# A change to a kernel

A Trainium2 kernel in raw Bass. Each change is traced through the code before it is run; then its result is given, and at the end why.

## The inputs

The reference program's inputs, by name, type and shape:

~~~text
L0_attn_x: float32 [2, 2048, 256]
L0_attn_ln1_w: float32 [256]
L0_attn_ln1_b: float32 [256]
L0_attn_q_w: float32 [64, 256]
L0_attn_q_b: float32 [64]
L0_attn_k_w: float32 [64, 256]
L0_attn_k_b: float32 [64]
L0_attn_v_w: float32 [256, 256]
L0_attn_v_b: float32 [256]
L0_attn_o_w: float32 [256, 256]
L0_attn_o_b: float32 [256]
L0_attn_ln2_w: float32 [256]
L0_attn_ln2_b: float32 [256]
L0_attn_f1_w: float32 [1024, 256]
L0_attn_f1_b: float32 [1024]
L0_attn_f2_w: float32 [256, 1024]
L0_attn_f2_b: float32 [256]
L0_ffn_gate_w: float32 [8, 256]
L0_ffn_w1: float32 [8, 1024, 256]
L0_ffn_b1: float32 [8, 1024]
L0_ffn_w2: float32 [8, 256, 1024]
L0_ffn_b2: float32 [8, 256]
L0_c: float32 [2, 256]
L0_wmod: float32 [256, 1536]
~~~

## The kernel

This version passes the check below. Parts that the changes do not touch are left out, as marked.

~~~python
from contextlib import ExitStack
import numpy as np
import concourse.bass as bass
from concourse import mybir
F32 = mybir.dt.float32
F32R = mybir.dt.float32r
BF16 = mybir.dt.bfloat16
I32 = mybir.dt.int32
U32 = mybir.dt.uint32
ALU = mybir.AluOpType
ACT = mybir.ActivationFunctionType
AX_X = mybir.AxisListType.X
# ... lines 13 to 20 stand in the diff
    B, N, D = x.shape
    KD = D // P
    H = f1.shape[-1]
    MH = H // P
    E = w1.shape[0]
    T = B * N
    TT = 2
    NT = B * TT
    GB = TT * P
    GW = NT * P
    NG = N // GB
# ... lines 32 to 34 left out
    ROW = D + 8
# ... lines 36 to 39 left out
    with ExitStack() as ctx:
# ... lines 41 to 47 left out
        def sb_over(name, shape, under, off=0):
            return nc.alloc_sbuf_tensor_at(name, shape, F32, offset=at[under] + off)
# ... lines 50 to 57 left out
        down_hi = [sb(f"down_hi{s}", [P, MH, D], F32R) for s in (0, 1)]
        down_lo = [sb_marked(f"down_lo{s}", [P, MH, D], F32R) for s in (0, 1)]
        FFN = 1
# ... lines 61 to 63 left out
        mod = sb("mod", [P, B, 6, D])
        SA, CA, GA, SB_, CB, GATE_B = range(6)
        b2_all = mod[:, :, 0:4, :]
        ob_bc = sb("ob_bc", [P, D])
        f2b_bc = sb("f2b_bc", [P, D])
# ... lines 69 to 84 left out
        neg_half = sb("neg_half", [P, NT])
        xa = sb("xa", [P, NT, D])
        hob = sb("hob", [P, NT, D])
        xn1 = sb("xn1", [P, NT, D])
# ... lines 89 to 93 left out
        elu = sb_marked("elu", [P, GW])
# ... lines 95 to 99 left out
        h2 = sb("h2", [P, NT, D])
        xn2 = sb("xn2", [P, NT, D])
        res = sb("res", [P, NT, D])
        x2 = sb("x2", [P, NT, D])
        h3 = sb("h3", [P, NT, ROW])
# ... lines 105 to 109 left out
        mv = [sb(f"mv{n}", [P, NT, 2]) for n in range(4)]
        neg_mean = [sb(f"neg_mean{n}", [P, NT]) for n in range(4)]
        shift = [sb(f"shift{n}", [P, NT]) for n in range(4)]
        ve = [sb(f"ve{n}", [P, NT]) for n in range(4)]
        rstd = [sb(f"rstd{n}", [P, NT]) for n in range(4)]
# ... lines 115 to 144 left out
        y = xn1[:, 0:THREE, :]
        R_RING = MH
        r_ring = sb_over("r_ring", [P, R_RING, THREE * P], "elu")
        r_hi = act_hi[:, :, 0:THREE * P]
        r_lo = act_lo[:, :, 0:THREE * P]
        rt_hi = xt1_hi[:, :, 0:THREE * P]
# ... lines 151 to 157 stand in the diff
        wvo_raw = hob[:, 0:2, :]
        rep = sb_over("rep", [P, 8, P], "xt2_hi")
        cvec = sb("cvec", [P, KD, B])
        csig = sb("csig", [P, KD, B])
        TP = [bank("tp0"), bank("tp1")]
        AT = [bank("at0"), bank("at1"), bank("at2")]
        FF = [bank("ff0"), bank("ff1")]
        YP = bank("yp")
        mod_bank = [TP[0], TP[1], FF[0], FF[1], FF[0], FF[1]]
        F1B = slice(D + 8, D + 8 + MH)
        down_bank = [FF[0], FF[1], AT[0], YP]
# ... lines 169 to 175 left out
            return s[name]
        for name in """ld_c ld_mod ld_mod_rest ld_vec ld_attn ld_ffn ld_first ld_rows consts mod_w mod_c silu_e silu_rep mod_mm mod_copied mod_ready
                prep_vec wvo_mm wvo_raw_ready wprep ffn_bias ffn_bias_mm bias_ready first_hi first_set pool_step dve_step
# ... lines 179 to 190 stand in the diff
        half_rows_bank = [TP, FF]
# ... lines 192 to 199 stand in the diff
            return src.rearrange("b (g t p) d -> b g p t d", t=TT, p=P)[b, g]
        def bc(ap, shape):
            return ap.broadcast_to(shape)
# ... lines 203 to 220 left out
        def _(sp):
# ... lines 222 to 224 left out
            for b in range(B):
                sp.dma_start(xa[:, TT * b:TT * b + TT, :], group_of(x, b, 0)).then_inc(s["x_loaded"], 16)
# ... lines 227 to 235 left out
            sp.dma_start(f1b[:], f1_b).then_inc(s["ld_ffn"], 16)
            sp.dma_start(raw_down[:], f2.rearrange("(m p) n -> p m n", p=P)).then_inc(s["ld_ffn"], 16)
            sp.dma_start(f2b_bc[:], f2_b.partition_broadcast(P)).then_inc(s["ld_ffn"], 16)
# ... lines 239 to 245 stand in the diff
                for b in range(B):
                    sp.dma_start(xa[:, TT * b:TT * b + TT, :], group_of(x, b, n)).then_inc(s["x_loaded"], 16)
# ... lines 248 to 254 stand in the diff
                    sp.dma_start(group_of(out, b, f), x2[:, TT * b:TT * b + TT, :]).then_inc(s["x2_stored"], 16)
            load_x(1)
            sp.wait_ge(s["wprep"], 4)
            load_residual(0)
# ... lines 259 to 264 left out
            load_residual(1)
            with sp.Fori(2, NG - 1) as i:
# ... lines 267 to 274 stand in the diff
            for e in range(E):
                sp.dma_start(b2_all[:, e // 4, e % 4, :], b2[e].partition_broadcast(P)).then_inc(s["b2_loaded"], 16)
# ... lines 277 to 281 left out
            sp.wait_ge(s["scattered"], 32 * NT * NG - 32 * TT)
            sp.wait_ge(s["scattered_too"], 32 * TT)
# ... lines 284 to 306 left out
        def _(pe):
# ... lines 308 to 387 left out
                transpose_group(h3, half_rows_bank[b], "t3_done", tiles)
# ... lines 389 to 411 left out
            def ffn_up(f, chunks, first=False):
                for m in chunks:
                    if m < 2:
                        if not first:
                            pe.wait_ge(s["ff2_read"], f * NT - NT + m + 1)
                    else:
                        pe.wait_ge(s["gelu_done"], f * MH + m - 1)
                    hid = slice(P * m, P * m + P)
                    product(FF[m % 2][:], lambda k: (up_hi[FFN][:, k, hid], up_lo[FFN][:, k, hid]),
                            lambda k: (xt2_hi[:, k, :], xt2_lo[:, k, :]), KD).then_inc(s["ff1_done"], 1)
            def ffn_down(f, tiles):
                for t in tiles:
                    if t < 2:
                        pe.wait_ge(s["gelu_done"], f * MH + MH - 1 + t)
                    tok = slice(P * t, P * t + P)
                    for m in range(MH):
                        if t == 0:
                            pe.wait_ge(s["act_split"], f * MH + m + 1)
                        first, last = m == 0, m == MH - 1
                        dst = down_bank[t][:, 0:D]
                        pe.matmul(dst, act_hi[:, m, tok], down_hi[FFN][:, m, :], start=first, stop=False)
                        pe.matmul(dst, act_hi[:, m, tok], down_lo[FFN][:, m, :], start=False, stop=False)
                        done = pe.matmul(dst, act_lo[:, m, tok], down_hi[FFN][:, m, :], start=False, stop=last)
                    done.then_inc(s["ff2_done"], 1)
            def keys_back(a):
                pe.wait_ge(s["qk_ready"], a + 1)
# ... lines 438 to 454 left out
            def attend(a):
                pe.wait_ge(s["kt_copied"], a + 1)
                for b, t, dst in ((0, 0, AT[0]), (0, 1, AT[1]), (1, 0, AT[2]), (1, 1, TP[0])):
# ... lines 458 to 462 left out
                    pe.matmul(dst[:, 0:DV], qk[:, q0:q0 + P], state[:, b, :], start=False, stop=True) \
                        .then_inc(s["av_done"], 1)
            def carry(a, b):
# ... lines 466 to 468 left out
                last.then_inc(s["kv_done"], 1)
            def iteration(i, A, F, G, NEXT, first=False):
                if F:
                    pe.wait_ge(s["t2_hi"], (i - 1) * KD + KD)
                    pe.wait_ge(s["t2_lo"], (i - 1) * KD + KD)
# ... lines 474 to 476 left out
                if A:
                    if G:
                        pe.wait_ge(s["ff2_read"], (i - 2) * NT + 3)
                    queries_keys(i)
                    values(i)
                if F:
                    ffn_up(i - 1, range(1, 2), first=not G)
                if first:
                    ffn_bias()
                if A:
# ... lines 487 to 507 stand in the diff
                    ffn_down(i - 1, (0,))
                if A:
                    if G:
                        pe.wait_ge(s["pos_ready"], i - 1)
                    carry(i, 1)
                if F:
                    ffn_down(i - 1, (1,))
                    if A:
                        pe.wait_ge(s["h2_ready"], i + 1)
# ... lines 517 to 547 left out
            pe.drain().then_inc(s["phase1_over"], 1)
# ... lines 549 to 562 left out
            def expert_up(u, width, w):
# ... lines 564 to 566 left out
                for m in range(MH):
                    pe.wait_ge(s["relu_done"], u * MH + width * max(0, m - len(banks) + 1))
# ... lines 569 to 574 left out
            def expert_down(u, width, w):
                pe.wait_ge(s["y_ready"], u)
                for t in range(width):
                    for m in range(MH):
                        if t == 0:
                            pe.wait_ge(s["r_split"], u * MH + width * (m + 1))
                        dst = y_bank[t][:, 0:D]
# ... lines 582 to 594 left out
            pe.wait_ge(s["phase1_over"], 5)
# ... lines 596 to 603 left out
        def _(act):
            steps = [0]
            def step(ins):
                steps[0] += 1
                ins.then_inc(s["act_step"], 1)
                act.wait_ge(s["act_step"], steps[0])
# ... lines 610 to 612 left out
            act.activation(csig[:], cvec[:], ACT.Exp, scale=-1.0).then_inc(s["silu_e"], 1)
            def normed(kind, n, src, dst):
                act.wait_ge(s[SHIFTED[kind]], n + 1)
                for t in range(NT):
                    last = act.activation(dst[:, t, 0:D], src[:, t, 0:D], ACT.Identity, bias=shift[kind][:, t:t + 1],
                                          scale=rstd[kind][:, t:t + 1])
# ... lines 619 to 644 stand in the diff
                for k in range(KD):
                    act.wait_ge(s["t3_done"], g * KD + k + 1)
                    act.activation(h3t[:, k, cols], half_rows_bank[b][k][:, cols], ACT.Copy).then_inc(s["t3_copied"], 1)
            def last_exp(b):
# ... lines 649 to 659 stand in the diff
                act.activation(up_hi[FFN][:, k, :], raw_up[:, k, :], ACT.Identity,
                               scale=vec[:, LN2W.start + k:LN2W.start + k + 1]).then_inc(s["ffn_bias"], 1)
            def mod_copies(n):
                for b in range(B):
                    act.wait_ge(s["mod_mm"], 2 * n + b + 1)
                    act.activation(mod[:, b, 2 * n:2 * n + 2, :].rearrange("p j d -> p (j d)"), mod_bank[2 * n + b][:],
                                   ACT.Copy).then_inc(s["mod_copied"], 1)
# ... lines 667 to 670 left out
            def head(hi, banks, done, sem_out, base):
                for k in range(KD):
                    act.wait_ge(s[done], base + k + 1)
                    act.activation(hi[:, k, :], banks[k][:], ACT.Copy).then_inc(s[sem_out], 1)
            def gelu(f, chunks):
                for m in chunks:
                    act.wait_ge(s["ff1_done"], f * MH + m + 1)
                    act.wait_ge(s["act_split"], f * MH + max(0, m - RING + 1))
                    act.activation(gelu_ring[:, m % RING, :], FF[m % 2][:], ACT.Gelu, bias=f1b[:, m:m + 1])
                    act.activation(act_hi[:, m, :], FF[m % 2][:], ACT.Gelu, bias=f1b[:, m:m + 1]) \
                        .then_inc(s["gelu_done"], 1)
            def iteration(i, A, F, G, NEXT, first=False):
# ... lines 683 to 690 stand in the diff
                if first:
                    down_heads()
# ... lines 693 to 700 stand in the diff
                    act.wait_ge(s["kt_done"], i + 1)
                    act.wait_ge(s["kv_done"], i * B)
                    act.activation(kt[:], AT[0][:].rearrange("p (t n) -> p t n", t=NT), ACT.Copy) \
                        .then_inc(s["kt_copied"], 1)
                if F:
# ... lines 706 to 729 stand in the diff
            norm_h(0)
            mod_copies(1)
            iteration(0, True, False, False, True, first=True)
            act.wait_ge(s["bias_ready"], 8)
            iteration(1, True, True, False, True)
            with act.Fori(2, NG - 1) as i:
# ... lines 736 to 744 stand in the diff
            act.drain().then_inc(s["phase1_over"], 1)
            act.wait_ge(s["table_ready"], 1)
# ... lines 747 to 749 left out
            act.wait_ge(s["phase1_over"], 5)
# ... lines 751 to 754 left out
            def expert_tile(u, width):
                if width == THREE:
                    act.wait_ge(s["rt_done"], u + THREE)
                    act.activation(rt_hi[:, :, TWO * P:THREE * P], TP[1][:, 0:KD * P].rearrange("p (k n) -> p k n", k=KD),
                                   ACT.Copy).then_inc(s["rt_hi_done"], 1)
                act.wait_ge(s["l2_done"], u)
                banks = up_bank[width]
                for m in range(MH):
                    src = banks[m % len(banks)][:, 0:P * width]
                    act.wait_ge(s["l1_done"], u * MH + width * (m + 1))
                    if m == 0:
                        act.wait_ge(s["r_split"], u * MH)
# ... lines 767 to 771 left out
            with act.Fori(0, E // 2) as pair:
                for w in (0, 1):
# ... lines 774 to 776 left out
                    act.activation(up_hi[1 - w][:], raw_up[:], ACT.Copy).then_inc(s["up_hi_ready"], 1)
                    act.wait_ge(s["relu_done"], units * MH)
# ... lines 779 to 784 left out
        def _(dve):
            steps = [0]
            base = [0]
            def step(ins, n=1):
                steps[0] += n
                ins.then_inc(s["dve_step"], n)
            def settle():
                dve.wait_ge(s["dve_step"], base[0] + steps[0])
# ... lines 793 to 813 left out
            for k in range(KD):
                for b in range(B):
                    V.tensor_scalar(rep[:, B * k + b, :], ones[:], csig[:, k, b:b + 1], None, ALU.mult) \
                        .then_inc(s["silu_rep"], 1)
            dve.wait_ge(s["ld_vec"], 16 * 5)
            for n, src in enumerate((LN1B, VB)):
# ... lines 820 to 826 stand in the diff
                alone(dve)
# ... lines 828 to 864 stand in the diff
                for b in range(B):
                    part = rows_[:, TT * b:TT * b + TT, 0:D]
                    last = V.tensor_tensor(part, part, mod[:, b, shift_row:shift_row + 1, :].broadcast_to([P, TT, D]),
# ... lines 868 to 873 stand in the diff
                V.tensor_scalar(mod[:, b, CA, :], mod_bank[b][:, D:2 * D], 1.0, None, ALU.add).then_inc(s["mod_ready"], 1)
            def floor_gate(row, scratch, done):
                g = mod[:, :, row, :]
                step(V.tensor_scalar(scratch, g, 0.0, 2.0, ALU.is_ge, ALU.mult))
                settle()
                step(V.tensor_scalar(scratch, scratch, 1.0, None, ALU.subtract))
                settle()
                step(V.tensor_tensor(g, g, scratch, ALU.mult))
                settle()
# ... lines 883 to 889 stand in the diff
                step(V.tensor_scalar(elu[:, P * k:P * k + P], wqk_raw[:, k, :],
                                     vec[:, LN1W.start + k:LN1W.start + k + 1], None, ALU.mult))
            settle()
            ewqk = elu[:, 0:KD * P].rearrange("p (k n) -> p k n", k=KD)
            V.tensor_copy(wqk_hi[:], ewqk).then_inc(s["wprep"], 1)
            dve.wait_ge(s["wprep"], 1)
            V.tensor_tensor(wqk_lo[:], ewqk, wqk_hi[:].bitcast(F32), ALU.subtract).then_inc(s["wprep"], 1)
# ... lines 897 to 902 left out
            V.tensor_copy(wvo_hi[:], h2[:, 0:2, :]).then_inc(s["wprep"], 1)
            dve.wait_ge(s["wprep"], 3)
            V.tensor_tensor(wvo_lo[:], h2[:, 0:2, :], wvo_hi[:].bitcast(F32), ALU.subtract).then_inc(s["wprep"], 1)
# ... lines 906 to 911 left out
            V.tensor_scalar(qkb[:, 1:2], qkb[:, 0:1], 1.0, None, ALU.add).then_inc(s["wprep"], 1)
# ... lines 913 to 932 left out
            def elu_min(a):
                dve.wait_ge(s["qk_done"], a + 1)
                V.tensor_scalar(elu[:], AT[0][:], qkb[:, 0:1], 0.0, ALU.add, ALU.min).then_inc(s["elu_min"], 1)
            def elu_max(a):
                dve.wait_ge(s["elu_exp"], a + 1)
                dve.wait_ge(s["av_done"], a * NT)
                step(V.scalar_tensor_tensor(qk[:], AT[0][:], qkb[:, 1:2], elu[:], ALU.add, ALU.max))
                settle()
                V.tensor_copy(kz[0:NF, :], qk[NF:P, :]).then_inc(s["qk_ready"], 1)
            def values_out(a):
                dve.wait_ge(s["kv_done"], a * B)
                for b in range(B):
                    dve.wait_ge(s["v_done"], a * B + b + 1)
                    V.tensor_tensor(val[:, TT * b:TT * b + TT, 0:D], AT[1 + b][:].rearrange("p (t n) -> p t n", t=TT),
                                    bvo_bc[:, None, :].broadcast_to([P, TT, D]), ALU.add).then_inc(s["v_ready"], 1)
            def split_act(f, chunks):
                for m in chunks:
                    dve.wait_ge(s["gelu_done"], f * MH + m + 1)
                    V.tensor_tensor(act_lo[:, m, :], gelu_ring[:, m % RING, :], act_hi[:, m, :].bitcast(F32),
                                    ALU.subtract).then_inc(s["act_split"], 1)
            def best_two(g, bank_=YP, tiles=WHOLE):
# ... lines 954 to 963 left out
                V.tensor_tensor(gap[:, tiles], top[:, tiles, 1], top[:, tiles, 0], ALU.subtract).then_inc(s["gap_ready"], 1)
# ... lines 965 to 977 left out
            def gate_weights(g, tiles=WHOLE):
# ... lines 979 to 983 left out
                V.tensor_copy(h3[:, tiles, META + 2], e2p1[:, tiles]).then_inc(s["weights_ready"], 1)
# ... lines 985 to 1009 left out
            def mask(a):
                for b in range(B):
                    dve.wait_ge(s["s_done"], a * B + b + 1)
                    V.tensor_tensor(probs[:, b, :], AT[1 + b][:, 0:3 * P], causal[:], ALU.mult).then_inc(s["masked"], 1)
# ... lines 1014 to 1019 stand in the diff
                settle()
                step(V.reciprocal(rden[:], rden[:]))
                settle()
                for t, bk in enumerate((AT[0], AT[1], AT[2], TP[0])):
                    last = V.scalar_tensor_tensor(h2[:, t, :], bk[:, 0:D], rden[:, t:t + 1], hob[:, t, :],
                                                  ALU.mult, ALU.add)
                last.then_inc(s["h2_ready"], 1)
            def carry_state(a, b):
                dve.wait_ge(s["kv_done"], a * B + b + 1)
# ... lines 1029 to 1036 stand in the diff
                for t in range(NT - 1):
# ... lines 1038 to 1047 stand in the diff
                if G:
                    tile_out(i - 2, NT - 1)
                if A:
                    rest(xt1_hi, xt1_lo, TP, "t1_hi", "t1_lo", i)
                if G:
# ... lines 1053 to 1074 stand in the diff
                    dve.wait_ge(s["mod_copied"], 4)
                    step(V.tensor_scalar(mod[:, :, CB, :], mod[:, :, CB, :], 1.0, None, ALU.add))
                    floor_gate(GATE_B, gb_bc[:], "mod_ready")
# ... lines 1078 to 1096 stand in the diff
                    split_act(i - 1, range(5, 6))
                if A:
                    attended(i)
                if F:
                    split_act(i - 1, range(6, 7))
                if G:
                    slots_of(i - 2)
                if F:
                    split_act(i - 1, range(7, 8))
                if A:
                    stats_2(i)
                    carry_state(i, 0)
# ... lines 1109 to 1114 stand in the diff
                if first:
                    down_rests(range(4))
                    dve.wait_ge(s["bias_ready"], 8)
                if F and A:
                    ffn_out(i - 1)
            iteration(0, True, False, False, True, first=True)
# ... lines 1121 to 1126 left out
            base[0] = (NG - 4) * DVE_ROUND
            iteration(NG - 1, True, True, True, False)
            iteration(NG, False, True, True, False)
            last = NG - 1
            dve.wait_ge(s["x2_stored"], last * 32)
# ... lines 1132 to 1144 stand in the diff
                    last_modulate(1)
                slots_of(HALVES[b][0], half_bank[b], HALVES[b][1])
                gate_weights(*HALVES[b])
            step(V.tensor_tensor(cnt_f[:, COUNT, :], next_slot[:], slot_base[:], ALU.subtract))
# ... lines 1149 to 1179 left out
            dve.drain().then_inc(s["phase1_over"], 1)
            dve.wait_ge(s["table_ready"], 1)
            dve.wait_ge(s["phase1_over"], 5)
            dve.wait_ge(s["b2_loaded"], 16 * E)
            def rows_rest(u):
                dve.wait_ge(s["rt_hi_done"], u + TWO)
                V.tensor_tensor(rt_lo[:, :, 0:TWO * P], TP[0][:].rearrange("p (k n) -> p k n", k=KD),
                                rt_hi[:, :, 0:TWO * P].bitcast(F32), ALU.subtract).then_inc(s["rt_lo_done"], TWO)
# ... lines 1188 to 1190 left out
            def third_rest(u):
                dve.wait_ge(s["rt_hi_done"], u + THREE)
                V.tensor_tensor(rt_lo[:, :, TWO * P:THREE * P], TP[1][:, 0:KD * P].rearrange("p (k n) -> p k n", k=KD),
                                rt_hi[:, :, TWO * P:THREE * P].bitcast(F32), ALU.subtract).then_inc(s["rt_lo_done"], 1)
            def expert_tile(e, u, width, pairs):
# ... lines 1196 to 1202 left out
                for m in range(MH):
                    dve.wait_ge(s["relu_done"], u * MH + width * (m + 1))
                    V.tensor_tensor(r_lo[:, m, 0:P * width], r_ring[:, m, 0:P * width],
                                    r_hi[:, m, 0:P * width].bitcast(F32), ALU.subtract).then_inc(s["r_split"], width)
# ... lines 1207 to 1220 left out
                for t in range(width):
# ... lines 1222 to 1224 left out
                    V.scalar_tensor_tensor(y[:, t, :], y[:, t, :], w_row[:, t:t + 1], g_row[:, t, :],
                                           ALU.mult, ALU.mult).then_inc(s["y_ready"], 1)
# ... lines 1227 to 1256 left out
        def _(pool):
            G_ = nc.gpsimd
            steps = [0]
            base = [0]
            def step(ins):
                steps[0] += 1
                ins.then_inc(s["pool_step"], 1)
            def settle():
                pool.wait_ge(s["pool_step"], base[0] + steps[0])
# ... lines 1266 to 1285 left out
            for t in range(TWO):
                G_.memset(pad_rows[:, t, META + 4:META + 5], float(T)).then_inc(s["pads_ready"], 1)
            step(G_.iota(skip_u[:], pattern=[[0, 1]], base=T, channel_multiplier=0))
            settle()
            G_.memset(e2[:], 0.0).then_inc(s["pads_ready"], 1)
            pool.drain().then_inc(s["consts"], 1)
            def power(kind, n):
                pool.wait_ge(s[NORMED[kind]], n * B)
                pool.wait_ge(s[VE[kind]], n * 2 + 2)
                step(G_.tensor_tensor(rstd[kind][:], ve[kind][:], neg_half[:], ALU.pow))
# ... lines 1296 to 1313 stand in the diff
                G_.tensor_tensor(hob[:], xa[:], ob_bc[:, None, :].broadcast_to([P, NT, D]), ALU.add) \
                    .then_inc(s["hob_ready"], 1)
            def scatter(g, tiles=WHOLE, done="scattered"):
# ... lines 1317 to 1319 left out
                for t in range(tiles.start, tiles.stop):
                    for c_ in range(2):
# ... lines 1322 to 1348 stand in the diff
                    power(NORM_2, i)
                if NEXT and not first:
                    power(NORM_1, i + 1)
                if NEXT:
                    h_plus_ob(i + 1)
# ... lines 1354 to 1361 stand in the diff
            pool.wait_ge(s["ld_ffn"], 16 * 6)
            pool.wait_ge(s["wprep"], 6)
            iteration(0, True, False, False, True, first=True)
# ... lines 1365 to 1368 left out
            with pool.Fori(2, NG - 1) as i:
                base[0] = (i - 2) * POOL_ROUND
                iteration(i, True, True, True, True)
            assert steps[0] - start == POOL_ROUND, steps[0] - start
            base[0] = (NG - 4) * POOL_ROUND
            iteration(NG - 1, True, True, True, False)
# ... lines 1375 to 1386 stand in the diff
            pool.wait_ge(s["act_split"], NG * MH)
            load_down(1)
            last_power(1)
            scatter(*HALVES[0])
# ... lines 1391 to 1393 left out
            pool.drain().then_inc(s["phase1_over"], 2)
            pool.wait_ge(s["phase1_over"], 5)
            pool.wait_ge(s["table_ready"], 1)
            def sum_rows(u, width):
                for t in range(width):
                    pool.wait_ge(s["y_ready"], u + t + 1)
                    alone(pool)
                    G_.indirect_dma_start(out.rearrange("b n d -> (b n) d"),
                                          bass.IndirectOffsetOnAxis(ap=tok_u[:, t:t + 1], axis=0),
                                          y[:, t, :], None, bounds_check=T - 1, oob_is_err=False,
                                          compute_op=ALU.add).then_inc(s["summed"], 16)
            pool.wait_ge(s["x2_stored"], 16 * B * NG)
            for t in range(2):
                G_.indirect_dma_start(out.rearrange("b n d -> (b n) d"),
                                      bass.IndirectOffsetOnAxis(ap=skip_u[:, 0:1], axis=0),
                                      pad_rows[:, t, 0:D], None, bounds_check=T - 1, oob_is_err=False,
                                      compute_op=ALU.add).then_inc(s["summed"], 16)
            pool.wait_ge(s["first_set"], 2)
            G_.memset(e2[:], 0.0).then_inc(s["down_ready"], 1)
            with pool.Fori(0, E // 2) as pair:
                for w in (0, 1):
# ... lines 1415 to 1419 left out
                    for n in range(DOWN_HEADS):
# ... lines 1421 to 1424 left out
                        part = slice(MH // DOWN_HEADS * n, MH // DOWN_HEADS * (n + 1))
                        G_.tensor_copy(down_hi[1 - w][:, part, :], raw_down[:, part, :]).then_inc(s["down_hi_ready"], 1)
# ... lines 1427 to 1476 left out
~~~

## The check

Each version is built for the chip and then run in the instruction-level simulator with its race detector on. The run must end, and the outputs must be finite and agree with the reference within bounds. A version can fail by a data race, a semaphore race, a deadlock, NaN or inf, wrong values, a read of memory that it has not written, or a refusal by the build. The simulator fills memory that was never written with NaN and refuses most reads of bytes that still belong to an earlier tile. The race detector takes semaphore waits and drains, with what follows from them, as order. Queue order serves between TensorE's matmuls and transposes, except in the row-tile case below; on another engine it does not order a compute instruction's write after an earlier compute instruction's read, whatever the distance. It also counts as data races, when nothing orders them, two engines on one PSUM bank and 32-partition quadrant, reads included; two matmuls from different row tiles of one tiling mode into one bank and quadrant; and two Pool instructions in which different Q7 cores both read or both write the same 16 partitions, the cores being counted from each operand's start partition. A wait on an engine's compute instruction covers its earlier compute instructions. Most reads of SBUF or PSUM bytes last written under another tensor's name are refused, padding included.

## Change 1, to the kernel above

~~~diff
--- before.py
+++ after.py
@@ -13,8 +13,8 @@
 P = 128
 LN_EPS = 1e-5
 ATTN_EPS = 1e-6
-DVE_ROUND = 67
-POOL_ROUND = 9
+DVE_ROUND = 75
+POOL_ROUND = 2
 DOWN_HEADS = 4
 def adaln_moe_program(nc, x, c, wmod, wqk, qk_b, ln1_w, ln1_b, v_w, v_b, o_w, o_b, ln2_w, ln2_b,
                       f1, f1_b, f2, f2_b, gate, w1, b1, w2, b2, out):
@@ -151,7 +151,9 @@
         rt_lo = xt1_lo[:, :, 0:THREE * P]
         wmod_raw = sb_over("wmod_raw", [P, KD, 6 * D], "act_lo")
         first_up = sb_over("first_up", [P, KD, H], "up_lo0")
-        first_down = sb_over("first_down", [P, MH, D], "down_lo0")
+        first_down = sb_over("first_down", [P, MH, D], "elu")
+        xr = sb_over("xr", [P, NT, D], "down_lo0")
+        u = xn1
         v_raw = x2[:, 0:2, :]
         o_raw = x2[:, 2:4, :]
         wqk_raw = res[:, 0, :].rearrange("p (k n) -> p k n", k=KD)
@@ -179,12 +181,12 @@
                 x_loaded xr_loaded x2_stored scattered scattered_too
                 t1_done t2_done t3_done qk_done v_done kt_done s_done av_done kv_done ff1_done ff2_done
                 gate_done rank_done t1_hi t2_hi t3_copied elu_exp gate_exp gelu_done kt_copied
-                t1_lo t2_lo xa_normed h_ready hob_ready xn1_ready elu_min qk_ready
+                t1_lo t2_lo h_ready hob_ready xn1_ready elu_min qk_ready
                 v_ready act_split gap_ready picked_ready pos_ready weights_ready masked h2_ready state_ready xn2_ready
-                ff2_read x2_ready h3_ready res_ready phase1_over
+                ff2_read x2_ready h3_ready res_ready phase1_over xr_last rstd_a_ready rstd_b_ready
                 table_ready prefilled padded rows_loaded up_loaded down_loaded up_hi_ready up_ready down_hi_ready down_ready rt_done l1_done l2_done relu_done rt_hi_done
                 r_split rt_lo_done meta_read y_ready summed b2_loaded gb_ready pads_ready act_step
-                passed ve_a_ready ve_1_ready ve_2_ready ve_b_ready shift_a_ready shift_1_ready shift_2_ready shift_b_ready h3_normed""".split():
+                passed ve_a_ready ve_1_ready ve_2_ready ve_b_ready shift_1_ready shift_2_ready""".split():
             S(name)
         WHOLE = slice(0, NT)
         HALVES = [(NG - 1 + b, slice(TT * b, TT * b + TT)) for b in range(B)]
@@ -192,8 +194,10 @@
         half_bank = [AT[1], AT[2]]
         NORM_A, NORM_1, NORM_2, NORM_B = range(4)
         VE = ["ve_a_ready", "ve_1_ready", "ve_2_ready", "ve_b_ready"]
-        SHIFTED = ["shift_a_ready", "shift_1_ready", "shift_2_ready", "shift_b_ready"]
-        NORMED = ["xa_normed", "xn1_ready", "xn2_ready", "h3_normed"]
+        SHIFTED = {NORM_1: "shift_1_ready", NORM_2: "shift_2_ready"}
+        NORMED = {NORM_1: "xn1_ready", NORM_2: "xn2_ready"}
+        SCALED = {NORM_A: "rstd_a_ready", NORM_B: "rstd_b_ready"}
+        APPLIED = {NORM_A: "h_ready", NORM_B: "h3_ready"}
         def alone(eng):
             eng.sem_inc(s["passed"], 1)
         def group_of(src, b, g):
@@ -239,7 +243,6 @@
             sp.dma_start(gate_sb[:], gate.rearrange("(k p) n -> p k n", p=P)).then_inc(s["ld_ffn"], 16)
             sp.dma_start(b1_all[:], b1).then_inc(s["ld_ffn"], 16)
             sp.dma_start(first_up[:], w1[0].rearrange("(k p) n -> p k n", p=P)).then_inc(s["ld_first"], 16)
-            sp.dma_start(first_down[:], w2[0].rearrange("(m p) n -> p m n", p=P)).then_inc(s["ld_first"], 16)
             def load_x(n):
                 sp.wait_ge(s["xn1_ready"], n * B)
                 sp.wait_ge(s["hob_ready"], n)
@@ -248,7 +251,12 @@
             def load_residual(a):
                 sp.wait_ge(s["x2_ready"], a * B)
                 for b in range(B):
-                    sp.dma_start(res[:, TT * b:TT * b + TT, :], group_of(x, b, a)).then_inc(s["xr_loaded"], 16)
+                    sp.dma_start(xr[:, TT * b:TT * b + TT, :], group_of(x, b, a)).then_inc(s["xr_loaded"], 16)
+            def load_last_residual():
+                sp.wait_ge(s["xn1_ready"], NG * B)
+                sp.wait_ge(s["hob_ready"], NG)
+                for b in range(B):
+                    sp.dma_start(xa[:, TT * b:TT * b + TT, :], group_of(x, b, NG - 1)).then_inc(s["xr_last"], 16)
             def store_x2(f):
                 sp.wait_ge(s["x2_ready"], f * B + B)
                 for b in range(B):
@@ -267,8 +275,11 @@
                 load_x(i + 1)
                 store_x2(i - 1)
                 load_residual(i)
+            load_last_residual()
+            sp.wait_ge(s["av_done"], NG * NT)
+            sp.wait_ge(s["kv_done"], NG * B)
+            sp.dma_start(first_down[:], w2[0].rearrange("(m p) n -> p m n", p=P)).then_inc(s["ld_first"], 16)
             store_x2(NG - 2)
-            load_residual(NG - 1)
             store_x2(NG - 1)
             sp.wait_ge(s["h3_ready"], NG + 1)
             sp.wait_ge(s["res_ready"], NG)
@@ -487,21 +498,19 @@
                     keys_back(i)
                     scores(i)
                 if F:
-                    ffn_up(i - 1, range(2, 5))
+                    ffn_up(i - 1, range(2, 6))
                 if G:
                     t3(i - 2, A)
                 if F:
-                    ffn_up(i - 1, range(5, 6))
+                    ffn_up(i - 1, range(6, 7))
                 if G:
                     route(i - 2)
                 if A:
                     attend(i)
                 if F:
-                    ffn_up(i - 1, range(6, 7))
+                    ffn_up(i - 1, range(7, 8))
                 if G:
                     ranks(i - 2)
-                if F:
-                    ffn_up(i - 1, range(7, 8))
                 if A:
                     carry(i, 0)
                 if F:
@@ -619,26 +628,14 @@
                     if t == TT - 1:
                         last.then_inc(s[NORMED[kind]], 1)
                 last.then_inc(s[NORMED[kind]], 1)
-            def norm_x(n):
-                normed(NORM_A, n, xa, xa)
-            def norm_h(n):
+            def norm_h(n, u_read=0):
                 act.wait_ge(s["t1_done"], n * KD)
+                if u_read:
+                    act.wait_ge(s["h3_ready"], u_read[0])
                 normed(NORM_1, n, xa, xn1)
             def norm_2(a):
                 act.wait_ge(s["t2_done"], a * KD)
                 normed(NORM_2, a, h2, xn2)
-            def last_norm(b):
-                g, tiles = HALVES[b]
-                act.wait_ge(s["t3_done"], (NG - 1) * KD)
-                if b == 0:
-                    act.wait_ge(s["scattered"], (NG - 2) * (32 * NT) + 32 * TT)
-                else:
-                    act.wait_ge(s["scattered_too"], 32 * TT)
-                act.wait_ge(s["shift_b_ready"], g + 1)
-                for t in range(tiles.start, tiles.stop):
-                    last = act.activation(h3[:, t, 0:D], x2[:, t, 0:D], ACT.Identity, bias=shift[NORM_B][:, t:t + 1],
-                                          scale=rstd[NORM_B][:, t:t + 1])
-                last.then_inc(s["h3_normed"], 1)
             def last_rows(b):
                 g, tiles = HALVES[b]
                 cols = slice(P * tiles.start, P * tiles.stop)
@@ -649,11 +646,6 @@
                 g, tiles = HALVES[b]
                 act.wait_ge(s["gap_ready"], g + 1)
                 act.activation(e2[:, tiles], gap[:, tiles], ACT.Exp).then_inc(s["gate_exp"], 1)
-            def norm_x2(g):
-                act.wait_ge(s["t3_done"], g * KD)
-                act.wait_ge(s["scattered"], g * (32 * NT))
-                normed(NORM_B, g, x2, h3)
-            norm_x(0)
             act.wait_ge(s["ld_vec"], 16 * 5)
             act.wait_ge(s["ld_ffn"], 16 * 6)
             for k in range(KD):
@@ -683,8 +675,6 @@
                 if A:
                     act.wait_ge(s["v_done"], i * 2)
                     head(xt1_hi, TP, "t1_done", "t1_hi", i * KD)
-                if first:
-                    norm_x(1)
                 if A:
                     act.wait_ge(s["elu_min"], i + 1)
                     act.activation(elu[:], elu[:], ACT.Exp).then_inc(s["elu_exp"], 1)
@@ -693,8 +683,6 @@
                 if F:
                     act.wait_ge(s["ff2_done"], (i - 1) * NT)
                     gelu(i - 1, range(0, 2))
-                if G:
-                    norm_x2(i - 2)
                 if F:
                     gelu(i - 1, range(2, 3))
                 if A:
@@ -706,24 +694,24 @@
                     gelu(i - 1, range(3, 5))
                 if G:
                     head(h3t, TP, "t3_done", "t3_copied", (i - 2) * KD)
-                if NEXT and not first:
-                    norm_x(i + 1)
+                if F and not A:
+                    act.wait_ge(s["ld_first"], 32)
+                    act.activation(down_hi[0][:], first_down[:], ACT.Copy).then_inc(s["first_hi"], 1)
                 if F:
                     gelu(i - 1, range(5, 8))
                 if G:
                     act.wait_ge(s["gap_ready"], i - 1)
                     act.activation(e2[:], gap[:], ACT.Exp).then_inc(s["gate_exp"], 1)
                 if first:
-                    act.wait_ge(s["ld_first"], 32)
+                    act.wait_ge(s["ld_first"], 16)
                     act.activation(up_hi[0][:], first_up[:], ACT.Copy).then_inc(s["first_hi"], 1)
-                    act.activation(down_hi[0][:], first_down[:], ACT.Copy).then_inc(s["first_hi"], 1)
                     norm_h(1)
                 if A:
                     norm_2(i)
                 if first:
                     mod_copies(2)
                 if NEXT and not first:
-                    norm_h(i + 1)
+                    norm_h(i + 1, G and [i - 1])
                 if A:
                     act.wait_ge(s["ff1_done"], i * MH)
                     head(xt2_hi, [AT[1], AT[2]], "t2_done", "t2_hi", i * KD)
@@ -736,9 +724,7 @@
                 iteration(i, True, True, True, True)
             iteration(NG - 1, True, True, True, False)
             iteration(NG, False, True, True, False)
-            last_norm(0)
             last_rows(0)
-            last_norm(1)
             last_exp(0)
             last_rows(1)
             last_exp(1)
@@ -820,7 +806,7 @@
                 for k in range(KD):
                     V.tensor_scalar(rep[:, 4 + 2 * n + k, :], ones[:], vec[:, src.start + k:src.start + k + 1], None,
                                     ALU.mult).then_inc(s["prep_vec"], 1)
-            def norm_stats(kind, n, src, tiles=WHOLE):
+            def moments(kind, src, tiles):
                 for t in range(tiles.start, tiles.stop):
                     step(V.bn_stats(stats[:, t, :], src[:, t, 0:D]))
                 settle()
@@ -828,37 +814,62 @@
                 for t in range(tiles.start, tiles.stop):
                     step(V.bn_aggr(mv[kind][:, t, :], stats[:, t, :]))
                 settle()
+            def norm_stats(kind, n, src):
+                moments(kind, src, WHOLE)
                 dve.wait_ge(s[SHIFTED[kind]], n)
-                V.tensor_scalar(neg_mean[kind][:, tiles], mv[kind][:, tiles, 0], -1.0, None, ALU.mult).then_inc(s[VE[kind]], 1)
+                V.tensor_scalar(neg_mean[kind][:], mv[kind][:, :, 0], -1.0, None, ALU.mult).then_inc(s[VE[kind]], 1)
+                V.tensor_scalar(ve[kind][:], mv[kind][:, :, 1], LN_EPS, None, ALU.add).then_inc(s[VE[kind]], 1)
+            def half(b):
+                return slice(TT * b, TT * b + TT)
+            def variances(kind, src, tiles):
+                moments(kind, src, tiles)
                 V.tensor_scalar(ve[kind][:, tiles], mv[kind][:, tiles, 1], LN_EPS, None, ALU.add).then_inc(s[VE[kind]], 1)
+            def centre(kind, dst, src, one_plus, tiles):
+                for t in range(tiles.start, tiles.stop):
+                    step(V.scalar_tensor_tensor(dst[:, t, 0:D], src[:, t, 0:D], mv[kind][:, t, 0:1],
+                                                mod[:, t // TT, one_plus, :], ALU.subtract, ALU.mult))
+            def scale(kind, dst, src, shift_row, tiles):
+                for t in range(tiles.start, tiles.stop):
+                    last = V.scalar_tensor_tensor(dst[:, t, 0:D], src[:, t, 0:D], rstd[kind][:, t:t + 1],
+                                                  mod[:, t // TT, shift_row, :], ALU.mult, ALU.add)
+                last.then_inc(s[APPLIED[kind]], 1)
             def stats_x(n):
                 dve.wait_ge(s["x_loaded"], n * 32 + 32)
-                norm_stats(NORM_A, n, xa)
+                variances(NORM_A, xa, WHOLE)
+            def centre_x():
+                centre(NORM_A, xa, xa, CA, WHOLE)
+            def h_of(n):
+                dve.wait_ge(s["rstd_a_ready"], n + 1)
+                settle()
+                scale(NORM_A, xa, xa, SA, WHOLE)
             def stats_h(n):
                 dve.wait_ge(s["h_ready"], n + 1)
                 norm_stats(NORM_1, n, xa)
             def stats_2(a):
                 dve.wait_ge(s["h2_ready"], a + 1)
                 norm_stats(NORM_2, a, h2)
-            def stats_x2(g):
-                dve.wait_ge(s["x2_ready"], g * B + B)
-                norm_stats(NORM_B, g, x2)
-            def last_stats(b):
+            def stats_x2(g, b):
+                dve.wait_ge(s["x2_ready"], g * B + b + 1)
+                variances(NORM_B, x2, half(b))
+            def last_modulate(b):
                 g, tiles = HALVES[b]
-                dve.wait_ge(s["x2_ready"], (NG - 1) * B + b + 1)
-                norm_stats(NORM_B, g, x2, tiles)
-            def last_modulate(b):
-                dve.wait_ge(s["h3_normed"], (NG - 1) * B + b + 1)
-                part = h3[:, HALVES[b][1], 0:D]
-                step(V.tensor_tensor(part, part, mod[:, b, CB:CB + 1, :].broadcast_to([P, TT, D]), ALU.mult))
-                settle()
-                V.tensor_tensor(part, part, mod[:, b, SB_:SB_ + 1, :].broadcast_to([P, TT, D]), ALU.add) \
-                    .then_inc(s["h3_ready"], 1)
-            def modulate_x2(g):
-                modulate(h3, g, "h3_normed", CB, SB_, "h3_ready")
-            def modulate(rows_, n, normed, one_plus, shift_row, done):
+                centre(NORM_B, u, x2, CB, tiles)
+                dve.wait_ge(s["t3_done"], (NG - 1) * KD)
+                if b == 0:
+                    dve.wait_ge(s["scattered"], (NG - 2) * (32 * NT) + 32 * TT)
+                else:
+                    dve.wait_ge(s["scattered_too"], 32 * TT)
+                dve.wait_ge(s["rstd_b_ready"], g + 1)
+                settle()
+                scale(NORM_B, h3, u, SB_, tiles)
+            def h3_of(g):
+                dve.wait_ge(s["t3_done"], g * KD)
+                dve.wait_ge(s["scattered"], g * (32 * NT))
+                dve.wait_ge(s["rstd_b_ready"], g + 1)
+                settle()
+                scale(NORM_B, h3, u, SB_, WHOLE)
+            def modulate(rows_, one_plus, shift_row, done):
                 for b in range(B):
-                    dve.wait_ge(s[normed], n * B + b + 1)
                     part = rows_[:, TT * b:TT * b + TT, 0:D]
                     step(V.tensor_tensor(part, part, mod[:, b, one_plus:one_plus + 1, :].broadcast_to([P, TT, D]), ALU.mult))
                 settle()
@@ -868,6 +879,10 @@
                                            ALU.add)
                 last.then_inc(s[done], 1)
             stats_x(0)
+            dve.wait_ge(s["rstd_a_ready"], 1)
+            for t in range(NT):
+                step(V.tensor_scalar(xa[:, t, :], xa[:, t, :], mv[NORM_A][:, t, 0:1], rstd[NORM_A][:, t:t + 1],
+                                     ALU.subtract, ALU.mult))
             for b in range(B):
                 dve.wait_ge(s["mod_mm"], b + 1)
                 step(V.tensor_copy(mod[:, b, SA, :], mod_bank[b][:, 0:D]))
@@ -883,7 +898,7 @@
                 V.scalar_tensor_tensor(g, g, 0.25, scratch, ALU.max, ALU.mult).then_inc(s[done], 1)
             settle()
             dve.wait_ge(s["mod_ready"], 2)
-            modulate(xa, 0, "xa_normed", CA, SA, "h_ready")
+            modulate(xa, CA, SA, "h_ready")
             dve.wait_ge(s["ld_attn"], 16 * 5)
             dve.wait_ge(s["ld_vec"], 16 * 5)
             for k in range(KD):
@@ -1014,6 +1029,7 @@
             def attended(a):
                 dve.wait_ge(s["hob_ready"], a + 1)
                 dve.wait_ge(s["res_ready"], a)
+                dve.wait_ge(s["xn2_ready"], a * B)
                 for t, bk in enumerate((AT[0], AT[1], AT[2], TP[0])):
                     dve.wait_ge(s["av_done"], a * NT + t + 1)
                     step(V.tensor_scalar(rden[:, t:t + 1], bk[:, D:D + 1], ATTN_EPS, None, ALU.add))
@@ -1029,8 +1045,7 @@
                 V.tensor_tensor(state[:, b, :], state[:, b, :], carry_bank[b][:, 0:DV], ALU.add).then_inc(s["state_ready"], 1)
             def tile_out(f, t):
                 dve.wait_ge(s["ff2_done"], f * NT + t + 1)
-                V.tensor_tensor(x2[:, t, :], down_bank[t][:, 0:D], mod[:, t // TT, GA, :], ALU.mult) \
-                    .then_inc(s["ff2_read"], 1)
+                V.tensor_tensor(x2[:, t, :], down_bank[t][:, 0:D], res[:, t, :], ALU.add).then_inc(s["ff2_read"], 1)
             def ffn_out(f):
                 dve.wait_ge(s["x2_stored"], f * 32)
                 dve.wait_ge(s["res_ready"], f + 1)
@@ -1038,10 +1053,19 @@
                     tile_out(f, t)
                     if t == TT - 1:
                         add_residual(f, 0)
-            def add_residual(f, b):
+                stats_x2(f, 0)
+            def add_residual(f, b, last=False):
                 dve.wait_ge(s["ff2_read"], f * NT + TT * b + TT)
-                part = slice(TT * b, TT * b + TT)
-                V.tensor_tensor(x2[:, part, :], x2[:, part, :], res[:, part, :], ALU.add).then_inc(s["x2_ready"], 1)
+                part = half(b)
+                step(V.tensor_tensor(x2[:, part, :], x2[:, part, :], mod[:, b, GA:GA + 1, :].broadcast_to([P, TT, D]),
+                                     ALU.mult))
+                settle()
+                if last:
+                    dve.wait_ge(s["xr_last"], 32)
+                else:
+                    dve.wait_ge(s["xr_loaded"], f * 32 + 32)
+                x_rows = xa if last else xr
+                V.tensor_tensor(x2[:, part, :], x2[:, part, :], x_rows[:, part, :], ALU.add).then_inc(s["x2_ready"], 1)
             def iteration(i, A, F, G, NEXT, first=False):
                 if F:
                     rest(xt2_hi, xt2_lo, [AT[1], AT[2]], "t2_hi", "t2_lo", i - 1)
@@ -1053,22 +1077,27 @@
                     add_residual(i - 2, 1)
                 if first:
                     stats_x(1)
+                    centre_x()
                 if A:
                     elu_min(i)
                 if G:
-                    stats_x2(i - 2)
+                    stats_x2(i - 2, 1)
                 if F and not A:
-                    dve.wait_ge(s["first_hi"], 2)
+                    dve.wait_ge(s["first_hi"], 1)
                     V.tensor_tensor(up_lo[0][:], first_up[:], up_hi[0][:].bitcast(F32), ALU.subtract) \
                         .then_inc(s["first_set"], 1)
                 if A:
                     elu_max(i)
                     values_out(i)
+                if G:
+                    centre(NORM_B, u, x2, CB, WHOLE)
                 if F:
                     split_act(i - 1, range(0, 2))
                 if first:
                     dve.wait_ge(s["ffn_bias_mm"], 1)
                     V.tensor_tensor(f1b[:], f1b[:], YP[:, F1B], ALU.add).then_inc(s["bias_ready"], 1)
+                if G:
+                    h3_of(i - 2)
                 if A:
                     mask(i)
                 if F and A and not G:
@@ -1078,19 +1107,21 @@
                     dve.wait_ge(s["mod_ready"], 4)
                     step(V.tensor_copy(gb_bc[:, 0, :], mod[:, 0, GATE_B, :]))
                     step(V.tensor_tensor(gb_bc[:, 1, :], mod[:, 1, GATE_B, :], mod[:, 0, GATE_B, :], ALU.subtract))
-                if G:
-                    modulate_x2(i - 2)
                 if F and not A:
+                    dve.wait_ge(s["first_hi"], 2)
                     V.tensor_tensor(down_lo[0][:], first_down[:], down_hi[0][:].bitcast(F32), ALU.subtract) \
                         .then_inc(s["first_set"], 1)
                 if first:
                     dve.wait_ge(s["mod_copied"], 2)
                     floor_gate(GA, gb_bc[:], "mod_ready")
+                    h_of(1)
                     stats_h(1)
                 elif NEXT:
                     stats_x(i + 1)
                 if F:
                     split_act(i - 1, range(2, 5))
+                if NEXT and not first:
+                    centre_x()
                 if G:
                     best_two(i - 2)
                 if F:
@@ -1109,6 +1140,7 @@
                 if G:
                     gate_weights(i - 2)
                 if NEXT and not first:
+                    h_of(i + 1)
                     stats_h(i + 1)
                 if A:
                     carry_state(i, 1)
@@ -1132,13 +1164,13 @@
             dve.wait_ge(s["res_ready"], NG)
             tile_out(last, 0)
             tile_out(last, 1)
-            add_residual(last, 0)
-            last_stats(0)
+            add_residual(last, 0, True)
+            stats_x2(last, 0)
             tile_out(last, 2)
             last_modulate(0)
             tile_out(last, 3)
-            add_residual(last, 1)
-            last_stats(1)
+            add_residual(last, 1, True)
+            stats_x2(last, 1)
             for b in range(B):
                 best_two(HALVES[b][0], half_bank[b], HALVES[b][1])
                 if b == 0:
@@ -1296,18 +1328,10 @@
                 settle()
                 G_.tensor_tensor(shift[kind][:], neg_mean[kind][:], rstd[kind][:], ALU.mult) \
                     .then_inc(s[SHIFTED[kind]], 1)
-            def modulate(dst, one_plus, shift, done):
-                for b in range(B):
-                    part = dst[:, TT * b:TT * b + TT, 0:D]
-                    step(G_.tensor_tensor(part, part, mod[:, b, one_plus:one_plus + 1, :].broadcast_to([P, TT, D]), ALU.mult))
-                settle()
-                for b in range(B):
-                    part = dst[:, TT * b:TT * b + TT, 0:D]
-                    last = G_.tensor_tensor(part, part, mod[:, b, shift:shift + 1, :].broadcast_to([P, TT, D]), ALU.add)
-                last.then_inc(s[done], 1)
-            def h_of(n):
-                pool.wait_ge(s["xa_normed"], n * B + B)
-                modulate(xa, CA, SA, "h_ready")
+            def scale_of(kind, n, ready):
+                pool.wait_ge(s[APPLIED[kind]], n)
+                pool.wait_ge(s[VE[kind]], ready)
+                G_.tensor_tensor(rstd[kind][:], ve[kind][:], neg_half[:], ALU.pow).then_inc(s[SCALED[kind]], 1)
             def h_plus_ob(n):
                 pool.wait_ge(s["h2_ready"], n)
                 pool.wait_ge(s["h_ready"], n + 1)
@@ -1322,27 +1346,22 @@
                         G_.indirect_dma_start(slots, bass.IndirectOffsetOnAxis(ap=pos_u[:, c_ * NT + t:c_ * NT + t + 1], axis=0),
                                               h3[:, t, :], None).then_inc(s[done], 16)
             def residual(a):
-                pool.wait_ge(s["xn2_ready"], a * B + B)
-                step(G_.tensor_tensor(h2[:], h2[:], f2b_bc[:, None, :].broadcast_to([P, NT, D]), ALU.add))
-                settle()
-                for b in range(B):
-                    part = h2[:, TT * b:TT * b + TT, :]
-                    step(G_.tensor_tensor(part, part, mod[:, b, GA:GA + 1, :].broadcast_to([P, TT, D]), ALU.mult))
-                settle()
-                pool.wait_ge(s["xr_loaded"], a * 32 + 32)
-                G_.tensor_tensor(res[:], res[:], h2[:], ALU.add).then_inc(s["res_ready"], 1)
+                pool.wait_ge(s["h2_ready"], a + 1)
+                pool.wait_ge(s["ff2_read"], a * NT)
+                G_.tensor_tensor(res[:], h2[:], f2b_bc[:, None, :].broadcast_to([P, NT, D]), ALU.add) \
+                    .then_inc(s["res_ready"], 1)
             def load_up(e):
                 G_.dma_start(raw_up[:], w1[e].rearrange("(k p) n -> p k n", p=P)).then_inc(s["up_loaded"], 16)
             def load_down(e):
                 G_.dma_start(raw_down[:], w2[e].rearrange("(m p) n -> p m n", p=P)).then_inc(s["down_loaded"], 16)
             def iteration(i, A, F, G, NEXT, first=False):
                 if G:
-                    power(NORM_B, i - 2)
+                    scale_of(NORM_B, i - 2, (i - 2) * B + B)
+                    pool.wait_ge(s["h3_ready"], i - 1)
                 if F:
                     residual(i - 1)
                 if NEXT:
-                    power(NORM_A, i + 1)
-                    h_of(i + 1)
+                    scale_of(NORM_A, i + 1, i + 2)
                 if first:
                     power(NORM_1, 1)
                 if A:
@@ -1354,8 +1373,8 @@
                 if G and A:
                     scatter(i - 2)
             pool.wait_ge(s["dve_step"], 7)
-            power(0, 0)
-            power(1, 0)
+            scale_of(NORM_A, 0, 1)
+            power(NORM_1, 0)
             pool.wait_ge(s["wvo_mm"], 2)
             pool.wait_ge(s["ld_attn"], 16 * 5)
             h_plus_ob(0)
@@ -1375,12 +1394,10 @@
             iteration(NG, False, True, True, False)
             def last_power(b):
                 g, tiles = HALVES[b]
-                pool.wait_ge(s["h3_normed"], (NG - 1) * B)
-                pool.wait_ge(s["ve_b_ready"], g * 2 + 2)
-                step(G_.tensor_tensor(rstd[NORM_B][:, tiles], ve[NORM_B][:, tiles], neg_half[:, tiles], ALU.pow))
-                settle()
-                G_.tensor_tensor(shift[NORM_B][:, tiles], neg_mean[NORM_B][:, tiles], rstd[NORM_B][:, tiles], ALU.mult) \
-                    .then_inc(s["shift_b_ready"], 1)
+                pool.wait_ge(s["h3_ready"], NG - 1)
+                pool.wait_ge(s["ve_b_ready"], (NG - 1) * B + b + 1)
+                G_.tensor_tensor(rstd[NORM_B][:, tiles], ve[NORM_B][:, tiles], neg_half[:, tiles], ALU.pow) \
+                    .then_inc(s["rstd_b_ready"], 1)
             scatter(NG - 2, HALVES[0][1])
             last_power(0)
             scatter(NG - 2, HALVES[1][1], "scattered_too")
~~~

### Trace

1. The hunks in order.
- Constants: DVE_ROUND 67→75, POOL_ROUND 9→2.
- Buffers: `first_down` moves to "elu"; `xr` is new over "down_lo0"; `u = xn1`.
- Semaphores: `xr_last`, `rstd_a_ready`, `rstd_b_ready` added; `xa_normed`, `h3_normed`, `shift_a_ready`, `shift_b_ready` dropped. SCALED and APPLIED are new.
- SP: residual x goes to `xr`, the last one to `xa`; the first_down DMA moves behind `av_done`/`kv_done`.
- PE: FFN chunks regrouped 2-5, 6, 7.
- ACT: norm_x, norm_x2 and last_norm removed; `norm_h` gains an `h3_ready` wait; the down_hi[0] copy moves to iteration NG.
- DVE: centre/scale replace the ACT norms and modulate; `tile_out` adds `res`; `add_residual` multiplies by GA and adds x.
- Pool: `scale_of` replaces power A/B and modulate; `residual` becomes one add.

2. Step counts. DVE, middle trip: stats_x2 stays 8, now as two halves. Two centres add 4+4, two `add_residual` steps add 2, the dropped modulate_x2 removes 2. 67+8 = 75. Pool, old: powers 4, residual 3, modulate 2 = 9. New: powers NORM_2 and NORM_1 = 2. Both constants agree.

3. Does writing `u` hit live xn1 data? In iteration i the DVE has passed `rest(xt1_hi...)` behind `t1_hi`, so PE has transposed xn1. ACT rewrites xn1 in `norm_h(i + 1, G and [i - 1])` after `h3_ready` ≥ i-1. h3_of(i-2) makes it exactly i-1. Iteration 1 has G false and no `u`. The DVE's own rewrite of `u` follows the settles in the moments and add_residual code, which cover the older h3_of. The last halves write `u` after iteration NG's settles. Closed.

4. `rstd` and `ve` reuse. NORM_A: Pool waits `h_ready` ≥ n and `ve_a_ready` ≥ n+1; the DVE waits `rstd_a_ready` ≥ n+1 in h_of before the next stats_x. For n=0 the explicit wait for 1 serves. NORM_B: `ve_b_ready` rises per half, and trip i asks (i-2)*B+B. stats_x2(i-1,0) overwrites ve only after h3_of waited `rstd_b_ready` ≥ i-1. At the end `rstd_b_ready` is NG-1, then NG and NG+1 from last_power; last_modulate asks g+1 = NG, NG+1. `h3_ready` ends at NG+1, as SP asks.

5. DVE read-after-write. Moments settle before centre reads `mv`; centre's writes are steps, and `settle()` stands before each scale. The opening tensor_scalar on xa is stepped, with settle before `modulate`. In add_residual, `ff2_read` is waited, then the product is settled before the x add. tensor_tensor takes one PSUM input and one SBUF input; two pointer scalars are both fp32. All legal.

6. `res` and `h2`. Pool writes res after `ff2_read` ≥ a*NT, all four tile_outs of the frame before; those are its only readers. attended overwrites h2 behind `res_ready` ≥ a and the new `xn2_ready` ≥ a*B, so Pool and ACT readers are done. (ff + h2 + f2b)*GA + x equals the old sum.

7. `xr`. load_residual(a) waits `x2_ready` ≥ a*B, after both adds of frame a-1; adds wait a*32+32. Frames 0..NG-2 use it. Frame NG-1 uses xa, loaded after `xn1_ready` ≥ NG*B and `hob_ready` ≥ NG, the last readers of h. down_lo[0] shares bytes with xr: its write in iteration NG comes after stats_x2(NG-2,1), which waits `x2_ready` ≥ (NG-1)*B and so covers the last xr read.

8. `first_down` at elu, 8*256*4 = 8192 B, starts with elu's 2048 B and covers neighbours whose declarations are left out. SP waits `av_done` NG*NT and `kv_done` NG*B, so PE is done with attention operands, and elu's readers precede qk_ready. Were `state` in this range, carry_state would race; the printed lines do not place it. `ld_first` 16 is met only by first_up, since the second DMA hangs behind ACT's later work. `first_hi` counts 1 then 2; both DVE waits match.

9. Cycles, middle trip. Pool: scale_of B, `h3_ready` i-1, residual(i-1), scale_of A, power 2, power 1, h_plus_ob. DVE: tile 3, stats, centre, h3_of, stats_x, centre_x, attended, stats_2, h_of, stats_h. attended asks `res_ready` i, given before scale_of A; h_of asks `rstd_a_ready` i+2, given before power 1. PE chunk 5 needs gelu 3, chunk 6 gelu 4, chunk 7 gelu 5; the DVE has split 0-4 before best_two. No circle. The first trip gives Pool scale_of(A,1) after `h_ready` 1, and h_of(1) follows.

10. Cycles, iteration NG. The DVE has split only chunks 0 and 1 when it waits `first_hi` ≥ 2. ACT reaches that copy after gelu 3 and 4 and head(t3). gelu 4 waits `act_split` ≥ f*MH + 5-RING, so this needs RING ≥ 3; with 2 it would hang. RING's value is left out. PE's t3 comes after chunk 5, which needs gelu 3 (2 splits suffice from RING 2 up), and `h3_ready`, already given. SP's DMA needs only iteration NG-1's attention, so `ld_first` 32 arrives.

11. SP end. store_x2(NG-2) now stands behind the attention waits; ffn_out(NG-2) needs stores only up to NG-3, issued in the loop. The b2 DMA overwrites mod rows 0-3 after `x2_ready` NG*B, `h3_ready` NG+1 and `res_ready` NG, covering GA and SB_.

12. Removed ACT norms carried waits for last_rows. h3t is still safe: `t3_done` of the last transposes covers the earlier PE route. The DVE's h3 writes keep `t3_done`, `scattered` and `scattered_too`.

13. Weighing: no fault follows from the printed lines. The riskiest items are the new `first_hi` ≥ 2 wait against RING, and the 8 KiB over elu. The riskiest new access, `u` over xn1, is closed by `act.wait_ge(s["h3_ready"], u_read[0])`. The forecast is a pass, with a hang in iteration NG as the main alternative.

Verdict before the run: it passes the check (chance of passing: 71 in 100).

### Result

The version passed the check. It also gave the right result on a Trainium2 chip.

## Why change 1 passed

A near version failed with a semaphore race:

~~~text
SemaphoreRace: DVE (I-4099) waits for semaphore $128 xr_loaded >= 224, which can be met by SP (I-152) (incremented it to 208), SP (I-157) (incremented it to 224) and also by SP (I-162) (incremented it to 240), SP (I-163) (incremented it to 256): on hardware the wait may pass after either.
~~~

From that version to this one:

~~~diff
--- before.py
+++ after.py
@@ -184,5 +184,5 @@
                 t1_lo t2_lo h_ready hob_ready xn1_ready elu_min qk_ready
                 v_ready act_split gap_ready picked_ready pos_ready weights_ready masked h2_ready state_ready xn2_ready
-                ff2_read x2_ready h3_ready res_ready phase1_over rstd_a_ready rstd_b_ready
+                ff2_read x2_ready h3_ready res_ready phase1_over xr_last rstd_a_ready rstd_b_ready
                 table_ready prefilled padded rows_loaded up_loaded down_loaded up_hi_ready up_ready down_hi_ready down_ready rt_done l1_done l2_done relu_done rt_hi_done
                 r_split rt_lo_done meta_read y_ready summed b2_loaded gb_ready pads_ready act_step
@@ -257,5 +257,5 @@
                 sp.wait_ge(s["hob_ready"], NG)
                 for b in range(B):
-                    sp.dma_start(xa[:, TT * b:TT * b + TT, :], group_of(x, b, NG - 1)).then_inc(s["xr_loaded"], 16)
+                    sp.dma_start(xa[:, TT * b:TT * b + TT, :], group_of(x, b, NG - 1)).then_inc(s["xr_last"], 16)
             def store_x2(f):
                 sp.wait_ge(s["x2_ready"], f * B + B)
@@ -1055,5 +1055,5 @@
                         add_residual(f, 0)
                 stats_x2(f, 0)
-            def add_residual(f, b, x_rows=xr):
+            def add_residual(f, b, last=False):
                 dve.wait_ge(s["ff2_read"], f * NT + TT * b + TT)
                 part = half(b)
@@ -1061,5 +1061,9 @@
                                      ALU.mult))
                 settle()
-                dve.wait_ge(s["xr_loaded"], f * 32 + 32)
+                if last:
+                    dve.wait_ge(s["xr_last"], 32)
+                else:
+                    dve.wait_ge(s["xr_loaded"], f * 32 + 32)
+                x_rows = xa if last else xr
                 V.tensor_tensor(x2[:, part, :], x2[:, part, :], x_rows[:, part, :], ALU.add).then_inc(s["x2_ready"], 1)
             def iteration(i, A, F, G, NEXT, first=False):
@@ -1161,10 +1165,10 @@
             tile_out(last, 0)
             tile_out(last, 1)
-            add_residual(last, 0, xa)
+            add_residual(last, 0, True)
             stats_x2(last, 0)
             tile_out(last, 2)
             last_modulate(0)
             tile_out(last, 3)
-            add_residual(last, 1, xa)
+            add_residual(last, 1, True)
             stats_x2(last, 1)
             for b in range(B):
~~~

The place most easily broken is the last residual load. In the loop, `load_residual(a)` first waits `sp.wait_ge(s["x2_ready"], a * B)`, so frame a-1's adds, and their waits on `xr_loaded`, are past before frame a's DMAs are issued. `load_last_residual` waits only for `xn1_ready` and `hob_ready`; neither shows that frame NG-2 has been added, or that its own loads have landed.

The near version put these loads on `xr_loaded` too. Its message counts them: 208 and 224 are frame 6's two loads (6*32+32 = 224), while 240 and 256 are frame 7's, so NG = 8. The wait for 224 could be filled by increments of either pair, with frame 6's rows not fully landed in `xr`.

This version gives the last pair its own semaphore, `.then_inc(s["xr_last"], 16)`, and the last adds wait `dve.wait_ge(s["xr_last"], 32)`. Nothing else raises it, and 32 is both full increments.

The deciding rule is in the message, and the Trainium skill's DMA page agrees: DMAs in flight together on one semaphore can pass a wait before the earlier one has landed. Which of the add waits I-4099 is stays unnamed; likely one of the two in frame 6's adds. The near version on a chip: not run.

The trace in hindsight. The forecast was right, but its reasons miss the main risk. Step 7 came nearest: it gave both `xa` waits and `a*32+32`, yet never asked whether the last loads could meet that wait, nor named `xr_last`. Step 13 therefore leaves it out: it names the `first_hi` wait, the 8 KiB over `elu` and the access of `u` over `xn1` as the riskiest.

Step 6 is false where it says of the tile_outs "those are its only readers"; `wqk_raw = res[:, 0, :]` is also read in the setup `V.tensor_scalar`. `residual(0)` comes after that through `h2_ready`.

Steps 8 and 10 rested on left-out lines. The result settles them for this kernel: no race over the 8192 bytes at `elu`, and no hang at `first_hi` ≥ 2, so RING is at least 3 by step 10's count.

To carry over. When a DMA moves to a new buffer and loses the wait that held it behind the consumer of the previous load, check whether it still raises a semaphore on which that consumer's wait may be pending, with nothing that orders it after the increments this wait counts; a separate semaphore for it closes the race.
